# A change to a kernel

A Trainium2 kernel in raw Bass. Each change is traced through the code before it is run; then its result is given, and at the end why.

## The inputs

From the reference program:

~~~python
kernel_name = 'mk_xattn_ffn_d2_seqx_r8_34f4f8'
~~~

The reference program's inputs, by name, type and shape:

~~~text
x: float32 [64, 64, 256]
ctx_2048: float32 [64, 64, 256]
L0_xattn_w_in: float32 [192, 64]
L0_xattn_b_in: float32 [192]
L0_xattn_w_out: float32 [64, 64]
L0_xattn_b_out: float32 [64]
L0_xattn_w_ct: float32 [64, 64]
L0_xattn_b_ct: float32 [64]
L0_ffn_weight: float32 [256, 256]
L0_ffn_scale: float32 [256]
L1_xattn_Wq: float32 [64, 64]
L1_xattn_bq: float32 [64]
L1_xattn_Wk: float32 [64, 64]
L1_xattn_bk: float32 [64]
L1_xattn_Wv: float32 [64, 64]
L1_xattn_bv: float32 [64]
L1_xattn_Wo: float32 [64, 64]
L1_xattn_bo: float32 [64]
L1_ffn_w_up_q: int32 [1024, 256]
L1_ffn_w_up_scale: float32 [1024, 4]
L1_ffn_b_up: float32 [1024]
L1_ffn_w_up_lora_a: float32 [256, 16]
L1_ffn_w_up_lora_b: float32 [16, 1024]
L1_ffn_w_down_q: int32 [256, 1024]
L1_ffn_w_down_scale: float32 [256, 16]
L1_ffn_b_down: float32 [256]
L1_ffn_w_down_lora_a: float32 [1024, 16]
L1_ffn_w_down_lora_b: float32 [16, 256]
~~~

## The kernel

This version passes the check below. Parts that the changes do not touch are left out, as marked.

~~~python
import concourse.bass as bass
from concourse import mybir
from contextlib import ExitStack
BATCH = 64
CH = 64
T = 256
HEADS = 8
HD = CH // HEADS
BAND = 64
FF = 1024
RANK = 16
QBLOCK = 64
P = 128
PAIRS = BATCH // 2
HPP = 2 * HEADS
PARTS = 3
SPLIT_ROWS = PARTS * PARTS * HD
SHIFT_ROW = 96
LN_EPS = 1e-5
FFN_EPS = 1e-7
MAX_NORM = 0.99
OUTSIDE = -1.0e30
WIN = T // 2 + BAND
RING = 3
VALUES_AT = (3, 2)
X_CHUNKS = 4
EARLY = PAIRS // X_CHUNKS
FF0_RING = 4
FF0_LAG = (2, 2, 4)
SCORE_BANKS = 3
AHEAD = 3
MINUS_ONES = -(1.0 + 383 / 2 ** 16)
COPY_ROW = 72
def at(r, k, ring=RING):
    i, u = r
    t = u + k
    return (i + t // ring, t % ring)
def num(r, ring=RING):
    return r[0] * ring + r[1]
def active(r, ring=RING):
    return not isinstance(r[0], int) or 0 <= num(r, ring) < PAIRS
JOBS = {
    "A": [("q", AHEAD), ("heads1", -1), ("v", 2), ("max0", 1), ("heads0", 0)],
    "B": [("max1", 0), ("k", AHEAD), ("back", -1), ("out", -1), ("mix", -1)],
}
FIRST_FULL, LAST_FULL = 1, PAIRS - 1 - AHEAD
def job_order(layer, bank, name, pair):
    jobs = [j for j in JOBS[bank] if layer == 0 or j[0] != "mix"]
    place = [j[0] for j in jobs].index(name)
    r = at(pair, -jobs[place][1])
    if isinstance(r[0], int):
        if not active(pair):
            return None
        n = sum(0 <= q + d < PAIRS for q in range(-AHEAD, num(r)) for _, d in jobs)
        return n + sum(0 <= num(r) + d < PAIRS for _, d in jobs[:place])
    before = sum(0 <= q + d < PAIRS for q in range(-AHEAD, FIRST_FULL) for _, d in jobs)
    return num(r) * len(jobs) + (before - FIRST_FULL * len(jobs) + place)
def build(nc, a, out):
    fp32 = mybir.dt.float32
    bf16 = mybir.dt.bfloat16
    i32 = mybir.dt.int32
    ALU = mybir.AluOpType
    ACT = mybir.ActivationFunctionType
    AX = mybir.AxisListType
    x_dram = a["x"].rearrange("(n b) c t -> (b c) n t", b=2)
    ctx_dram = a["ctx"].rearrange("(n b) c t -> n (b c) t", b=2)
    out_dram = out.rearrange("(n b) c t -> (b c) n t", b=2)
    stack = ExitStack()
    with stack:
        def sb(name, shape, dt=fp32):
            return stack.enter_context(nc.sbuf_tensor(name, shape, dt))
        def sem(name):
            return stack.enter_context(nc.semaphore(name))
        X = sb("X", [P, PAIRS, T])
        ident = sb("ident", [P, P])
        ident16 = sb("ident16", [P, P], bf16)
        band16 = sb("band16", [P, 2 * WIN], bf16)
        rope = sb("rope", [P, 2, T])
        att_w = [sb("att_w0", [P, 5, P]), sb("att_w1", [P, 4, P])]
        att_b = [sb("att_b0", [P, 5]), sb("att_b1", [P, 4])]
        out_bias = sb("out_bias", [P, 2])
        ff0_w = sb("ff0_w", [P, 2, T])
        ff0_scale = sb("ff0_scale", [P, T])
        up_w = sb("up_w", [P, 2, FF])
        down_w = sb("down_w", [P, FF // P, T])
        up_b = sb("up_b", [P, FF // P])
        down_b = sb("down_b", [P, T])
        up_scale = sb("up_scale", [P, FF // P, T // QBLOCK])
        down_scale = sb("down_scale", [P, 2, FF // QBLOCK])
        stats = sb("stats", [P, PAIRS, 6])
        mean = sb("mean", [P, PAIRS])
        var = sb("var", [P, PAIRS])
        rstd = sb("rstd", [P, PAIRS])
        tmp = sb("tmp", [P, 4, PAIRS])
        sumsq = sb("sumsq", [P, PAIRS])
        gain = sb("gain", [P, PAIRS])
        Qs = sb("Qs", [P, RING, HPP, T], bf16)
        Ks = sb("Ks", [P, RING, HPP, T], bf16)
        probs = sb("probs", [P, 8, 2 * T])
        V = sb("V", [P, RING, 2, HPP, 32])
        xn = sb("xn", [P, RING, T])
        side = sb("side", [P, RING, T])
        Qp = sb("Qp", [P, RING, PARTS, T], bf16)
        Kp = sb("Kp", [P, RING, PARTS, T], bf16)
        q_rest = sb("q_rest", [P, RING, T])
        k_rest = sb("k_rest", [P, RING, T])
        rot = sb("rot", [P, 4, T])
        row_max = sb("row_max", [P, RING, HPP, 2])
        max_parts = sb("max_parts", [P, 2, PARTS, HPP], bf16)
        max_rest = sb("max_rest", [P, 2, HPP])
        max_rows = sb("max_rows", [PARTS * HPP, 2, P], bf16)
        heads_sb = sb("heads_sb", [P, 2, 2 * T])
        rcp = sb("rcp", [P, 2, HPP])
        normed = sb("normed", [P, RING, 2, P])
        mixed_in = sb("mixed_in", [P, T])
        relu_out = rot[:, 0, :]
        gated = rot[:, 1, :]
        band_raw = rot[:, :, :].rearrange("p a t -> p (a t)")[:, 0:2 * WIN]
        ff = sb("ff", [P, PAIRS, T])
        ff0_xT = [xn[:, 0, :], xn[:, 1, :], xn[:, 2, :], normed[:, 0, :, :].rearrange("p a b -> p (a b)")]
        ff0_xn = [q_rest[:, 0, :], q_rest[:, 1, :], q_rest[:, 2, :], k_rest[:, 0, :]]
        junk = k_rest[:, 1:3, :]
        xT = (Ks[:, 0:2, :, :].rearrange("p a h t -> p (a h t)").bitcast(fp32)[:, 0:4 * T * 2]
              .rearrange("p (a b t) -> p a b t", a=2, b=2))
        up_raw = ff[:, 0:FF // P, :].bitcast(i32)
        down_raw = ff[:, FF // P:2 * FF // P, :].rearrange("p (a b) t -> p a (b t)", a=2).bitcast(i32)
        lora = probs[0:RANK, :, :].rearrange("p h t -> p (h t)")
        lora_in = lora[:, 0:T + FF]
        lora_out = lora[:, T + FF:2 * (T + FF)]
        up_f = ff[:, 2 * FF // P:3 * FF // P, :]
        down_f = ff[:, 3 * FF // P:4 * FF // P, :].rearrange("p (a b) t -> p a (b t)", a=2)
        hidden = [Qs[:, 0:2, :, :].rearrange("p a h t -> p (a h t)").bitcast(fp32)
                  .rearrange("p (h t) -> p h t", h=FF // P), probs]
        bank = [stack.enter_context(nc.psum_tensor(f"bank{n}", [P, 512], fp32)) for n in range(8)]
        exp_bank, pv_bank = bank[2:4], bank[4]
        score_bank = [bank[0], bank[1], bank[5]]
        job_bank = {"A": bank[6], "B": bank[7]}
        max_bank = {b: job_bank[b][0:PARTS * HPP, 0:P // 2].bitcast(bf16) for b in "AB"}
        passed = sem("passed")
        weights0_in = sem("weights0_in")
        consts_in = sem("consts_in")
        rounded = sem("rounded")
        x_in = [sem(f"x_in{c}") for c in range(X_CHUNKS)]
        ffn_in = sem("ffn_in")
        stored = sem("stored")
        cleared_q = sem("cleared_q")
        cleared_k = sem("cleared_k")
        x_vec = sem("x_vec")
        prep_ps = sem("prep_ps")
        prep_read = sem("prep_read")
        dequant_up = sem("dequant_up")
        dequant_down = sem("dequant_down")
        ff0_scaled = sem("ff0_scaled")
        ln_vec = sem("ln_vec")
        ln_var = sem("ln_var")
        ln_std = sem("ln_std")
        ln_ready = sem("ln_ready")
        L = []
        for l in range(2):
            L.append({n: sem(f"L{l}_{n}") for n in (
                "xn_ready", "side_in0", "side_in1", "side_in2", "A_filled", "A_read", "B_filled", "B_read", "q_high", "k_high",
                "q_mid", "k_mid", "q_parts", "k_parts", "turned", "rot_mul", "rot_sum", "q_in0", "q_in1", "q_in2", "k_in0", "k_in1", "k_in2",
                "stack_in0", "stack_in1", "stack_in2", "scored", "maxed", "max_step0", "max_step1", "max_parts0", "max_parts1", "max_in0", "max_in1", "shifted", "exped",
                "masked", "mask_step", "pv_done", "heads_out", "rcp_done", "mixed", "relued", "gated")})
        f_xn = sem("f_xn")
        f_xT = sem("f_xT")
        f_xTs = sem("f_xTs")
        f_mm = sem("f_mm")
        f_sq = sem("f_sq")
        f_keep = sem("f_keep")
        f_norm = sem("f_norm")
        f_root = sem("f_root")
        f_tanh = sem("f_tanh")
        f_step = sem("f_step")
        f_upd = sem("f_upd")
        g_xn = sem("g_xn")
        g_xT = sem("g_xT")
        g_xTs = sem("g_xTs")
        g_bias = sem("g_bias")
        g_up = sem("g_up")
        g_relu = sem("g_relu")
        g_down = sem("g_down")
        g_upd = sem("g_upd")
        SCALE = float(HD) ** -0.5
        win_of = [WIN, T]
        start_of = [lambda blk: blk * BAND, lambda blk: 0]
        STACK_IN = PARTS * 16
        HB = FF // P
        CONSTS = 5
        PREP_JOBS = {-2: range(0, HB), -1: range(HB, 4 * HB)}
        PREP_READS = FF // P + 2
        PREP_BANKS = bank[2:5]
        JOBS_B = len(JOBS["B"]) * PAIRS
        FFN_LOADS = 10
        NORM_STEPS = 6
        CHUNK = 4
        chunk_xn = [xn[:, 0, :], xn[:, 1, :], side[:, 0, :], side[:, 1, :]]
        def bank_of(pair, h):
            return score_bank[(HPP * pair[1] + h) % SCORE_BANKS]
        def iterations(e, body, extra=None, last=True):
            for n in range(-AHEAD, RING):
                body((n // RING, n % RING))
                if extra:
                    extra(n)
            with e.Fori(1, (LAST_FULL + 1) // RING) as i:
                for u in range(RING):
                    body((i, u))
            for n in range((LAST_FULL + 1) // RING * RING, PAIRS + (1 if last else 0)):
                body((n // RING, n % RING))
                if extra:
                    extra(n)
        def ff0_steps(e, step, tail, norm=None):
# ... lines 213 to 221 left out
            if norm:
                norm()
            for n in range(PAIRS - FF0_RING, PAIRS + max(FF0_LAG)):
                step((n // FF0_RING, n % FF0_RING))
        def ff0_early(pair):
            return isinstance(pair[0], int) and num(pair, FF0_RING) < 2 * FF0_RING - FF0_LAG[0]
        def ff0_bank(pair):
            return bank[2 + (pair[1] % 2 if ff0_early(pair) else pair[1])]
        TAIL = ((PAIRS - 1) // RING, (PAIRS - 1) % RING)
        TAIL_NORM = PAIRS - CHUNK
        def wait_job(e, s, l, b, name, pair, what):
            n = job_order(l, b, name, pair)
            if n is not None:
                e.wait_ge(s[f"{b}_{what}"], n + 1)
        def wait_bank(e, s, l, b, name, pair):
            n = job_order(l, b, name, pair)
            if not (isinstance(n, int) and n == 0):
                e.wait_ge(s[f"{b}_read"], n)
        def wait_some(e, s, value):
            if not (isinstance(value, int) and value <= 0):
                e.wait_ge(s, value)
        def wait_apart(e, *waits):
            for w, v in waits:
                if v is not None and not (isinstance(v, int) and v <= 0):
                    e.wait_ge(w, v)
                    if not isinstance(v, int):
                        e.sem_inc(passed, 1)
        def job_wait(s, l, b, name, pair, what):
            n = job_order(l, b, name, pair)
            return s[f"{b}_{what}"], None if n is None else n + 1
        block = stack.enter_context(nc.Block())
        def sync_attention(e, l):
            s = L[l]
            q_stack, k_stack = Qs[:, :, :, :].tensor, Ks[:, :, :, :].tensor
            def load_side(pair):
                if not active(pair):
                    return
                if l == 0:
                    wait_apart(e, (s["gated"], num(pair) - RING + 1))
                else:
                    wait_apart(e, job_wait(s, l, "A", "v", at(pair, -RING), "filled"))
                e.dma_start(side[:, pair[1], :], ctx_dram[num(pair)]).then_inc(s[f"side_in{pair[1]}"], 16)
            n, slot = PARTS * HD, HPP * T
            row = RING * slot
            def lay_out(pair):
# ... lines 267 to 269 left out
                first = u * slot
                wait_apart(e, (s["q_parts"], num(pair) + 1), (s["shifted"], (num(pair) - RING + 1) * HPP))
                for j in range(PARTS):
                    dst = bass.AP(q_stack, first + j * row, [[PARTS * row, HD], [T, HPP], [1, T]])
                    e.dma_start(dst, Qp[:, u, j, :]).then_inc(s[f"q_in{u}"], 16)
                e.wait_ge(s["k_parts"], num(pair) + 1)
                for i in range(PARTS):
                    e.dma_start(Ks[COPY_ROW + i * HD:COPY_ROW + (i + 1) * HD, u, :, :],
                                Kp[:, u, i, :]).then_inc(s[f"k_in{u}"], 16)
            def replicate(pair):
                if not active(pair):
                    return
                u = pair[1]
                first = u * slot
                e.wait_ge(s[f"q_in{u}"], (pair[0] + 1) * PARTS * 16)
                for i in range(1, PARTS):
                    e.dma_start(Qs[i * n:(i + 1) * n, u, :, :], Qs[0:n, u, :, :]).then_inc(s[f"stack_in{u}"], 16)
                e.wait_ge(s[f"k_in{u}"], (pair[0] + 1) * PARTS * 16)
                e.dma_start(bass.AP(k_stack, first, [[row, SPLIT_ROWS], [1, slot]]),
                            bass.AP(k_stack, first + COPY_ROW * row, [[row, n], [0, PARTS], [1, slot]])
                            ).then_inc(s[f"stack_in{u}"], 16)
            def shift_rows(pair, half):
                if not active(pair):
                    return
                wait_job(e, s, l, *(("A", "max0"), ("B", "max1"))[half], pair, "read")
                e.dma_start(Qs[SHIFT_ROW:SHIFT_ROW + PARTS, pair[1], half * HEADS:(half + 1) * HEADS, :],
                            max_rows[:, half, :]).then_inc(s[f"max_in{half}"], 16)
            def iteration(r):
                load_side(at(r, AHEAD + 1 if l else 0))
                lay_out(at(r, 2))
                shift_rows(r, 1)
                replicate(at(r, 2))
                shift_rows(at(r, 1), 0)
            if l:
                load_side((0, 0))
            iterations(e, iteration)
        @block.sync
        def _(e):
            e.dma_start(att_w[0][:, :, :], a["att_w0"]).then_inc(weights0_in, 16)
            e.dma_start(att_b[0][:, :], a["att_b0"]).then_inc(weights0_in, 16)
            e.dma_start(ident[:, :], a["ident"]).then_inc(consts_in, 16)
            e.dma_start(band_raw, a["band"]).then_inc(consts_in, 16)
            e.dma_start(att_w[1][:, :, :], a["att_w1"]).then_inc(consts_in, 16)
            e.dma_start(att_b[1][:, :], a["att_b1"]).then_inc(consts_in, 16)
            e.dma_start(rope[:, :, :], a["rope"]).then_inc(consts_in, 16)
            e.wait_ge(cleared_q, 3)
            e.wait_ge(cleared_k, 2)
            sync_attention(e, 0)
            e.wait_ge(L[0]["B_read"], JOBS_B)
            sync_attention(e, 1)
            with e.Fori(0, PAIRS // CHUNK) as c:
                e.wait_ge(g_upd, c * CHUNK + CHUNK)
                e.dma_start(out_dram[:, bass.ds(c * CHUNK, CHUNK), :],
                            X[:, bass.ds(c * CHUNK, CHUNK), :]).then_inc(stored, 16)
            e.wait_ge(stored, PAIRS // CHUNK * 16)
        def tensor_attention(e, l, extra=None):
            s = L[l]
            w = att_w[l]
            WQ, WK, WV, WO = 0, 1, 2, 3
            win, start = win_of[l], start_of[l]
            def score_head(pair, h):
                if not active(pair):
                    return
                n = num(pair) * HPP + h
                if h == 0:
                    e.wait_ge(s[f"stack_in{pair[1]}"], (pair[0] + 1) * STACK_IN)
                wait_some(e, s["maxed"], n - SCORE_BANKS + 1)
                dst = bank_of(pair, h)
                if l == 0:
                    nc.tensor.matmul(dst[:, 0:2 * win], ident16[:, :], band16[:, :], start=True, stop=False)
                for blk in range(2):
                    last = nc.tensor.matmul(dst[:, blk * win:(blk + 1) * win],
                                            Qs[0:SHIFT_ROW, pair[1], h, blk * P:(blk + 1) * P],
                                            Ks[0:SHIFT_ROW, pair[1], h, start(blk):start(blk) + win],
                                            start=(l == 1), stop=(l == 1 or blk == 1))
                last.then_inc(s["scored"], 1)
            def shifted_head(pair, h):
                if not active(pair):
                    return
                n = num(pair) * HPP + h
                if h % HEADS == 0:
                    e.wait_ge(s[f"max_in{h // HEADS}"], (num(pair) + 1) * 16)
                wait_some(e, s["exped"], n - 1)
                dst = exp_bank[h % 2]
                for blk in range(2):
                    last = nc.tensor.matmul(dst[:, blk * win:(blk + 1) * win],
                                            Ks[:, pair[1], h, blk * P:(blk + 1) * P],
                                            Qs[:, pair[1], h, start(blk):start(blk) + win],
                                            start=True, stop=True)
                last.then_inc(s["shifted"], 1)
            def values_group(pair, g):
                if not active(pair):
                    return
                if l == 0:
                    e.wait_ge(s["masked"], num(pair) * 4 + g + 1)
                else:
                    e.wait_ge(s["exped"], num(pair) * HPP + 4 * g + 4)
                if g == 0:
                    wait_job(e, s, l, "A", "v", pair, "read")
                if g % 2 == 0:
                    wait_some(e, s["heads_out"], num(pair) * 2 + g // 2)
                dst = pv_bank
                for blk in range(2):
                    for j in range(4):
                        head = 4 * g + j
                        first = (g % 2) * T + start(blk)
                        last = nc.tensor.matmul(dst[32 * j:32 * j + 32, first:first + win],
                                                V[:, pair[1], blk, head, :],
                                                probs[:, head % 8, blk * win:(blk + 1) * win],
                                                start=(blk == 0), stop=(blk == 1), skip_group_check=True)
                last.then_inc(s["pv_done"], 1)
            def project(b, name, pair, weight, source, wait):
                if not active(pair):
                    return
                wait()
                wait_bank(e, s, l, b, name, pair)
                nc.tensor.matmul(job_bank[b][:, 0:T], w[:, weight, :], source,
                                 start=True, stop=True).then_inc(s[f"{b}_filled"], 1)
            def project_v(pair):
                if not active(pair):
                    return
                src = side if l else xn
                wait_bank(e, s, l, "A", "v", pair)
                for blk in range(2):
                    last = nc.tensor.matmul(job_bank["A"][:, blk * P:(blk + 1) * P],
                                            src[:, pair[1], blk * P:(blk + 1) * P], w[:, WV, :],
                                            start=True, stop=True)
                last.then_inc(s["A_filled"], 1)
            def turn_max(b, pair, half):
                if not active(pair):
                    return
                wait_apart(e, (s[f"{b}_read"], job_order(l, b, f"max{half}", pair)),
                        (s[f"max_parts{half}"], num(pair) + 1))
                nc.tensor.transpose(max_bank[b], max_parts[:, half, :, :].rearrange("p n h -> p (n h)"),
                                    ident16[:, :]).then_inc(s[f"{b}_filled"], 1)
            def turn_heads(pair, half):
                if not active(pair):
                    return
                wait_bank(e, s, l, "A", f"heads{half}", pair)
                e.wait_ge(s["heads_out"], num(pair) * 2 + half + 1)
                for blk in range(2):
                    for g in range(2):
                        last = nc.tensor.transpose(job_bank["A"][:, (blk * 2 + g) * P:(blk * 2 + g + 1) * P],
                                                   heads_sb[:, half, g * T + blk * P:g * T + (blk + 1) * P],
                                                   ident[:, :])
                last.then_inc(s["A_filled"], 1)
            def turn_back(pair):
                if not active(pair):
                    return
                wait_bank(e, s, l, "B", "back", pair)
                wait_job(e, s, l, "A", "heads1", pair, "read")
                for blk in range(2):
                    last = nc.tensor.transpose(job_bank["B"][:, blk * P:(blk + 1) * P],
                                               normed[:, pair[1], blk, :], ident[:, :])
                last.then_inc(s["B_filled"], 1)
# ... lines 425 to 429 left out
            def iteration(r):
                p1, p2, p3, m1 = at(r, 1), at(r, 2), at(r, AHEAD), at(r, -1)
                for h in range(HPP):
                    if h == 3:
                        turn_max("B", r, 1)
# ... lines 435 to 459 left out
                    if h % 4 == VALUES_AT[l]:
                        values_group(m1 if h < 4 else r, (h // 4 - 1) % 4)
            iterations(e, iteration, extra and (lambda n: extra(e, n)), last=False)
            return tail
        def tensor_prepare(e, n):
# ... lines 465 to 473 left out
            for job in PREP_JOBS[n]:
# ... lines 475 to 477 left out
                if job % 4 == 0:
                    wait_some(e, prep_read, job // 4 - 2)
                dst = PREP_BANKS[job // 4 % 3][:, job % 4 * P:(job % 4 + 1) * P]
                if which == "down":
                    nc.tensor.matmul(dst, down_f[:, blk, hb * P:(hb + 1) * P], ident[:, :], start=True, stop=False)
                    nc.tensor.matmul(dst, lora_in[:, T + hb * P:T + (hb + 1) * P],
                                     lora_out[:, FF + blk * P:FF + (blk + 1) * P],
                                     start=False, stop=True).then_inc(prep_ps, 1)
                else:
                    nc.tensor.matmul(dst, up_f[:, hb, blk * P:(blk + 1) * P], ident[:, :], start=True, stop=False)
                    nc.tensor.matmul(dst, lora_in[:, blk * P:(blk + 1) * P], lora_out[:, hb * P:(hb + 1) * P],
                                     start=False, stop=True).then_inc(prep_ps, 1)
            if n == -1:
                wait_some(e, prep_read, HB - 2)
                for l in range(2):
                    nc.tensor.matmul(PREP_BANKS[HB % 3][:, l:l + 1], att_w[l][:, 3, :], att_b[l][:, 2:3],
                                     start=True, stop=True).then_inc(prep_ps, 1)
                e.wait_ge(prep_read, PREP_READS)
        @block.tensor
        def _(e):
            e.wait_ge(weights0_in, 2 * 16)
            tail = tensor_attention(e, 0, tensor_prepare)
            def ff0(pair):
                n, u = num(pair, FF0_RING), pair[1]
                if active(pair, FF0_RING):
                    e.wait_ge(f_xn, n + 1)
                    wait_some(e, f_xTs, n - 1)
                    for blk in range(2):
                        last = nc.tensor.transpose(bank[u % 2][:, blk * P:(blk + 1) * P],
                                                   ff0_xn[u][:, blk * P:(blk + 1) * P], ident[:, :])
                    last.then_inc(f_xT, 1)
                late = at(pair, -FF0_LAG[0], FF0_RING)
                n, u = num(late, FF0_RING), late[1]
                if active(late, FF0_RING):
                    e.wait_ge(f_xTs, n + 1)
                    wait_some(e, f_keep, n - 1 if ff0_early(late) else n - FF0_RING + 1)
                    for blk in range(2):
                        last = nc.tensor.matmul(ff0_bank(late)[:, 0:T], ff0_xT[u][:, blk * P:(blk + 1) * P],
                                                ff0_w[:, blk, :], start=(blk == 0), stop=(blk == 1))
                    last.then_inc(f_mm, 1)
            e.wait_ge(L[0]["maxed"], PAIRS * HPP)
            e.wait_ge(L[0]["exped"], PAIRS * HPP)
            e.wait_ge(ff0_scaled, 2)
            ff0_steps(e, ff0, tail)
            e.wait_ge(f_keep, PAIRS)
            tail = tensor_attention(e, 1)
            def turn_chunk(c, cu):
                for j in range(CHUNK):
                    e.wait_ge(g_xn, c * CHUNK + j + 1)
                    if j == 0:
                        wait_some(e, g_xTs, 2 * c)
                    for blk in range(2):
                        last = nc.tensor.transpose(bank[blk][:, j * P:(j + 1) * P],
                                                   chunk_xn[j][:, blk * P:(blk + 1) * P], ident[:, :])
                    last.then_inc(g_xT, 1)
            def up_chunk(c, cu, beside={}):
                e.wait_ge(g_xTs, 2 * c + 2)
                for hb in range(HB):
                    if hb in beside:
                        beside[hb]()
                    wait_some(e, g_relu, HB * c + hb - 1)
                    for blk in range(2):
                        last = nc.tensor.matmul(bank[2 + hb % 2][:, :], up_w[:, blk, hb * P:(hb + 1) * P],
                                                xT[:, cu, blk, :], start=(blk == 0), stop=(blk == 1))
                    last.then_inc(g_up, 1)
            def down_chunk(c, cu):
                e.wait_ge(g_relu, HB * c + HB)
                for j in range(CHUNK):
                    wait_some(e, g_upd, CHUNK * c + j - 1)
                    for hb in range(HB):
                        last = nc.tensor.matmul(bank[4 + j % 2][:, 0:T],
                                                hidden[cu][:, hb, j * P:(j + 1) * P], down_w[:, hb, :],
                                                start=(hb == 0), stop=(hb == HB - 1))
                    last.then_inc(g_down, 1)
            e.wait_ge(L[1]["maxed"], PAIRS * HPP)
            e.wait_ge(L[1]["exped"], PAIRS * HPP)
            turn_chunk(0, 0)
            up_chunk(0, 0, tail)
# ... lines 556 to 566 left out
        def scalar_attention(e, l, extra=None):
            s = L[l]
            b = att_b[l]
            win, start = win_of[l], start_of[l]
            def exp_head(pair, h):
                if not active(pair):
                    return
                n = num(pair) * HPP + h
                e.wait_ge(s["shifted"], n + 1)
                if h % 4 == 0:
                    wait_some(e, s["pv_done"], num(pair) * 4 + h // 4 - 1)
                nc.scalar.activation(probs[:, h % 8, 0:2 * win], exp_bank[h % 2][:, 0:2 * win], ACT.Exp,
                                     scale=SCALE).then_inc(s["exped"], 1)
            def high_part(bk, name, pair, parts, column):
                if not active(pair):
# ... lines 582 to 593 left out
            def turn_rows(bk, name, pair, n, column):
                if not active(pair):
                    return
                wait_job(e, s, l, bk, name, pair, "filled")
                wait_some(e, s["rot_sum"], num(pair) * 2 - 1 + n)
                half = P // 2
                for here, there in ((slice(0, half), slice(half, P)), (slice(half, P), slice(0, half))):
                    nc.scalar.activation(rot[here, 2 * n + 1, :], job_bank[bk][there, 0:T], ACT.Identity,
                                         bias=b[there, column:column + 1]).then_inc(s["turned"], 1)
            def values_out(pair):
                if not active(pair):
                    return
                wait_job(e, s, l, "A", "v", pair, "filled")
                wait_some(e, s["pv_done"], (num(pair) - RING + 1) * 4)
                nc.scalar.activation(V[:, pair[1], :, :, 0:HD].rearrange("p b h d -> p (b h) d"),
                                     job_bank["A"][:, 0:2 * P].rearrange("p (n d) -> p n d", d=HD),
                                     ACT.Copy).then_inc(s["A_read"], 1)
            def heads_out(pair, half):
                if not active(pair):
                    return
                e.wait_ge(s["pv_done"], num(pair) * 4 + 2 * half + 2)
                wait_job(e, s, l, "A", f"heads{half}", at(pair, -1), "filled")
                nc.scalar.activation(heads_sb[:, half, :], pv_bank[:, :],
                                     ACT.Copy).then_inc(s["heads_out"], 1)
            def max_out(bk, pair, half):
                if not active(pair):
                    return
                wait_job(e, s, l, bk, f"max{half}", pair, "filled")
                wait_some(e, s[f"max_in{half}"], num(pair) * 16)
                nc.scalar.activation(max_rows[:, half, :], max_bank[bk], ACT.Copy).then_inc(s[f"{bk}_read"], 1)
            def back_out(pair):
                if not active(pair):
                    return
                wait_job(e, s, l, "B", "back", pair, "filled")
                nc.scalar.activation(mixed_in[:, :], job_bank["B"][:, 0:T], ACT.Copy).then_inc(s["B_read"], 1)
            def relu(pair):
                if not active(pair):
                    return
                wait_job(e, s, l, "B", "out", pair, "filled")
                wait_some(e, s["gated"], num(pair))
                nc.scalar.activation(relu_out, job_bank["B"][:, 0:T], ACT.Relu,
                                     bias=out_bias[:, 0:1]).then_inc(s["B_read"], 1)
# ... lines 636 to 638 left out
            def iteration(r):
                p1, p2, p3, m1 = at(r, 1), at(r, 2), at(r, AHEAD), at(r, -1)
                for h in range(HPP):
                    if h == 2 and l == 0:
                        high_part("A", "q", p3, Qp, 0)
# ... lines 644 to 667 left out
                    exp_head(r, h)
            iterations(e, iteration, extra and (lambda n: extra(e, n)), last=False)
            return tail
        def scalar_sqrt(first, end):
            nc.scalar.activation(rstd[:, first:end], var[:, first:end], ACT.Sqrt).then_inc(ln_std, 1)
        def scalar_edges(e, n):
            if n == 0:
                e.wait_ge(ln_var, 6)
                scalar_sqrt(EARLY, PAIRS)
            if n == TAIL_NORM + 1:
                e.wait_ge(ln_var, 7)
                scalar_sqrt(0, TAIL_NORM)
        def scalar_loads(e):
            e.dma_start(ff0_w[:, :, :], a["ff0_w"].rearrange("(b p) n -> p b n", p=P)).then_inc(ffn_in, 16)
            e.dma_start(ff0_scale[:, :], a["ff0_scale"].partition_broadcast(P)).then_inc(ffn_in, 16)
            e.dma_start(down_b[:, :], a["down_b"].partition_broadcast(P)).then_inc(ffn_in, 16)
            e.dma_start(up_b[:, :], a["up_b"]).then_inc(ffn_in, 16)
            e.dma_start(up_raw, a["up_q"].rearrange("(b p) n -> p b n", p=P)).then_inc(ffn_in, 16)
            e.dma_start(up_scale[:, :, :], a["up_scale"].rearrange("(b p) n -> p b n", p=P)).then_inc(ffn_in, 16)
            e.dma_start(down_raw, a["down_q"].rearrange("(b p) n -> p b n", p=P)).then_inc(ffn_in, 16)
            e.dma_start(down_scale[:, :, :],
                        a["down_scale"].rearrange("(b p) n -> p b n", p=P)).then_inc(ffn_in, 16)
            e.dma_start(lora_in, a["lora_in"]).then_inc(ffn_in, 16)
            e.dma_start(lora_out, a["lora_out"]).then_inc(ffn_in, 16)
        def scalar_prepare(e, n):
            if n == -AHEAD:
                e.wait_ge(consts_in, CONSTS * 16)
                nc.scalar.activation(ident16[:, :], ident[:, :], ACT.Copy).then_inc(rounded, 1)
                nc.scalar.activation(band16[:, :], band_raw, ACT.Copy).then_inc(rounded, 1)
            if n in PREP_JOBS:
                for b in range(PREP_JOBS[n].start // 4, PREP_JOBS[n].stop // 4):
                    e.wait_ge(prep_ps, 4 * b + 4)
                    if b < HB // 2:
                        dst = down_w[:, 2 * b:2 * b + 2, :].rearrange("p h t -> p (h t)")
                    else:
                        dst = up_w[:, (b - HB // 2) // 2, b % 2 * 4 * P:(b % 2 + 1) * 4 * P]
                    nc.scalar.activation(dst, PREP_BANKS[b % 3][:, :], ACT.Copy).then_inc(prep_read, 1)
            if n == -1:
                e.wait_ge(prep_ps, 4 * HB + 2)
# ... lines 707 to 716 left out
        def _(e):
# ... lines 718 to 740 left out
            def norm():
                e.wait_ge(ln_var, 4)
                scalar_sqrt(TAIL_NORM, PAIRS)
# ... lines 744 to 751 left out
            def turn_out(c, cu):
                e.wait_ge(g_xT, CHUNK * c + CHUNK)
                wait_some(e, g_up, HB * c - HB)
                for blk in range(2):
                    nc.scalar.activation(xT[:, cu, blk, :], bank[blk][:, :], ACT.Copy).then_inc(g_xTs, 1)
            def relu_chunk(c, cu, beside={}):
                wait_some(e, g_down, CHUNK * c - CHUNK)
                for hb in range(HB):
                    if hb in beside:
                        beside[hb]()
                    e.wait_ge(g_up, HB * c + hb + 1)
                    nc.scalar.activation(hidden[cu][:, hb, :], bank[2 + hb % 2][:, :], ACT.Relu,
                                         bias=up_b[:, hb:hb + 1]).then_inc(g_relu, 1)
# ... lines 765 to 770 left out
            with e.Fori(1, PAIRS // CHUNK // 2) as i:
# ... lines 772 to 774 left out
                relu_chunk(i * 2 + 1, 1)
        def dequantise(e, engine, dst, raw, scale, blocks, signal):
            e.wait_ge(ffn_in, FFN_LOADS * 16)
            engine.tensor_scalar(dst, raw, 7.5, None, ALU.subtract).then_inc(signal, 1)
            e.wait_ge(signal, 1)
            flat = dst.rearrange("p a b -> p (a b)").rearrange("p (s q) -> p s q", q=QBLOCK)
            engine.tensor_tensor(flat, flat, scale[:, :, :].rearrange("p a s -> p (a s)").unsqueeze(2)
                                 .broadcast_to([P, blocks, QBLOCK]), ALU.mult).then_inc(signal, 1)
        def split_max(e, engine, s, l, pair, half):
            if not active(pair):
                return
            src = row_max[:, pair[1], half * HEADS:(half + 1) * HEADS, :].rearrange("p h b -> p (h b)")
            step, done = s[f"max_step{half}"], num(pair) * PARTS
            parts, rest = max_parts[:, half, :, :], max_rest[:, half, :]
            wait_apart(e, (s["maxed"], num(pair) * HPP + HEADS * (half + 1)),
                       job_wait(s, l, *(("A", "max0"), ("B", "max1"))[half], at(pair, -1), "filled"))
            engine.tensor_scalar(parts[:, 0, :], src, 1.0, None, ALU.mult).then_inc(step, 1)
# ... lines 792 to 798 left out
        def vector_stats(e, pair_value, signal=None):
            nc.vector.bn_stats(stats[:, pair_value, :], X[:, pair_value, :]).then_inc(signal or ln_vec, 1)
        def vector_norm(e, round_, first, end, vec, base):
            c = slice(first, end)
            e.wait_ge(vec, base)
            me, mo = stats[:, c, 1], stats[:, c, 4]
            nc.vector.tensor_tensor(tmp[:, 0, c], me, mo, ALU.add).then_inc(vec, 1)
            nc.vector.tensor_tensor(tmp[:, 1, c], me, mo, ALU.subtract).then_inc(vec, 1)
            nc.vector.tensor_tensor(tmp[:, 2, c], stats[:, c, 2], stats[:, c, 5], ALU.add).then_inc(vec, 1)
            e.wait_ge(vec, base + 3)
            nc.vector.tensor_scalar(mean[:, c], tmp[:, 0, c], 0.5, None, ALU.mult).then_inc(vec, 1)
            nc.vector.scalar_tensor_tensor(out=tmp[:, 3, c], in0=tmp[:, 1, c], scalar=0.25, in1=tmp[:, 1, c],
                                           op0=ALU.mult, op1=ALU.mult).then_inc(vec, 1)
            nc.vector.tensor_scalar(tmp[:, 2, c], tmp[:, 2, c], 1.0 / T, LN_EPS, ALU.mult,
                                    ALU.add).then_inc(vec, 1)
            e.wait_ge(vec, base + NORM_STEPS)
            nc.vector.tensor_tensor(var[:, c], tmp[:, 2, c], tmp[:, 3, c], ALU.add).then_inc(ln_var, 1)
            e.wait_ge(ln_std, round_)
            nc.vector.reciprocal(rstd[:, c], rstd[:, c]).then_inc(ln_ready, 1)
            e.wait_ge(ln_ready, round_)
        def vector_prepare(e, n):
            if n == -AHEAD:
                dequantise(e, nc.vector, down_f, down_raw, down_scale, 2 * FF // QBLOCK, dequant_down)
            c = n + AHEAD + 1
            if c < X_CHUNKS:
                e.wait_ge(x_in[c], 16)
                for pair in range(c * EARLY, (c + 1) * EARLY):
                    vector_stats(e, pair, x_vec)
            if n == TAIL_NORM + 1:
                vector_norm(e, 3, 0, TAIL_NORM, ln_vec, n)
            if n == 0:
                vector_norm(e, 2, EARLY, PAIRS, x_vec, PAIRS + NORM_STEPS)
        def ff0_update(e, part):
            pairs = range(part * EARLY, (part + 1) * EARLY)
            for n in pairs:
                nc.vector.scalar_tensor_tensor(out=X[:, n, :], in0=ff[:, n, :], scalar=gain[:, n:n + 1],
                                               in1=X[:, n, :], op0=ALU.mult, op1=ALU.add).then_inc(f_upd, 1)
            for n in pairs:
                e.wait_ge(f_upd, n + 1)
                vector_stats(e, n)
        def vector_edges(e, n):
            if n == TAIL_NORM + 1:
                vector_norm(e, 7, 0, TAIL_NORM, ln_vec, 2 * PAIRS + 4 * NORM_STEPS + n)
            if n > 0:
                return
            part = n + AHEAD + 1
            if part < PAIRS // EARLY:
                ff0_update(e, part)
            if n == 0:
                vector_norm(e, 6, EARLY, PAIRS, ln_vec, 2 * PAIRS + 3 * NORM_STEPS)
        def vector_apply(pair_value, dst, signal):
            nc.vector.tensor_scalar(dst, X[:, pair_value, :], mean[:, bass.ds(pair_value, 1)],
                                    rstd[:, bass.ds(pair_value, 1)], ALU.subtract, ALU.mult).then_inc(signal, 1)
        def vector_attention(e, l, extra=None):
            s = L[l]
            b = att_b[l]
            win = win_of[l]
            def apply(pair):
                if not active(pair):
                    return
                if l == 0:
                    wait_job(e, s, l, "A", "v", at(pair, -RING), "filled")
                else:
                    wait_job(e, s, l, "A", "q", at(pair, -RING), "filled")
                vector_apply(num(pair), xn[:, pair[1], :], s["xn_ready"])
            def maximum(pair, h):
                if not active(pair):
                    return
                if h % HEADS == 0:
                    wait_job(e, s, l, *(("A", "max0"), ("B", "max1"))[h // HEADS], at(pair, -RING), "filled")
                e.wait_ge(s["scored"], num(pair) * HPP + h + 1)
                nc.vector.tensor_reduce(row_max[:, pair[1], h, :],
                                        bank_of(pair, h)[:, 0:2 * win].rearrange("p (b k) -> p b k", b=2),
                                        AX.X, ALU.max).then_inc(s["maxed"], 1)
            def rest_of(bk, name, pair, parts, rest, column):
                if not active(pair):
                    return
                e.wait_ge(s[f"{name}_high"], num(pair) + 1)
                wait_some(e, s[f"{name}_parts"], num(pair) - RING + 1)
                nc.vector.scalar_tensor_tensor(out=rest[:, pair[1], :], in0=job_bank[bk][:, 0:T],
                                               scalar=b[:, column:column + 1], in1=parts[:, pair[1], 0, :],
                                               op0=ALU.add, op1=ALU.subtract).then_inc(s[f"{bk}_read"], 1)
            def rotate(bk, name, pair, n, column):
                if not active(pair):
                    return
                e.wait_ge(s["turned"], num(pair) * 4 + 2 * n + 2)
                wait_some(e, s["rot_sum"], num(pair) * 2 - 1 + n)
                nc.vector.scalar_tensor_tensor(out=rot[:, 2 * n, :], in0=job_bank[bk][:, 0:T],
                                               scalar=b[:, column:column + 1], in1=rope[:, 0, :],
                                               op0=ALU.add, op1=ALU.mult).then_inc(s[f"{bk}_read"], 1)
            def normalise(pair, half):
                if not active(pair):
                    return
                wait_job(e, s, l, "A", f"heads{half}", pair, "filled")
                turned = job_bank["A"][:, :].rearrange("p (n c) -> p n c", c=32)
                nc.vector.reciprocal(rcp[:, half, :], turned[:, :, HD]).then_inc(s["rcp_done"], 1)
                e.wait_ge(s["rcp_done"], num(pair) * 2 + half + 1)
                wait_job(e, s, l, "B", "back", at(pair, -RING), "filled")
                nc.vector.tensor_tensor(
                    normed[:, pair[1], :, half * CH:(half + 1) * CH].rearrange("p b (h d) -> p b h d", d=HD),
                    turned[:, :, 0:HD].rearrange("p (b h) d -> p b h d", b=2),
                    rcp[:, half, :].rearrange("p (b h) -> p b h", b=2).unsqueeze(3)
                    .broadcast_to([P, 2, HEADS, HD]),
                    ALU.mult).then_inc(s["A_read"], 1)
            def update(pair):
                if not active(pair):
                    return
                last = "mix" if l == 0 else "out"
                wait_job(e, s, l, "B", last, pair, "filled")
                bias = b[:, 4:5] if l == 0 else out_bias[:, 1:2]
                nc.vector.scalar_tensor_tensor(out=X[:, num(pair), :], in0=job_bank["B"][:, 0:T], scalar=bias,
                                               in1=X[:, num(pair), :], op0=ALU.add,
                                               op1=ALU.add).then_inc(s["B_read"], 1)
                wait_job(e, s, l, "B", last, pair, "read")
                vector_stats(e, num(pair))
            tail = {3: lambda: normalise(TAIL, 1), 8: lambda: update(TAIL)}
            def iteration(r):
                p1, p3, m1 = at(r, 1), at(r, AHEAD), at(r, -1)
                for h in range(HPP):
                    if h == 5:
                        normalise(m1, 1)
                    if h == 6:
                        apply(at(r, AHEAD + 1))
                    if h == (14, 10)[l]:
                        update(m1)
                    if h == 14:
                        normalise(r, 0)
                    maximum(p1, h)
                    if h == 2 and l == 1:
                        rotate("A", "q", p3, 0, 0)
                    if h == 5 and l == 1:
                        rotate("B", "k", p3, 1, 1)
                    if h == 2 and l == 0:
                        rest_of("A", "q", p3, Qp, q_rest, 0)
                    if h == 4 and l == 0:
                        rest_of("B", "k", p3, Kp, k_rest, 1)
                    if l == 0 and h in (0, HEADS):
                        split_max(e, nc.vector, s, l, p1 if h else r, 1 - h // HEADS)
            apply((0, 0))
            iterations(e, iteration, extra and (lambda n: extra(e, n)), last=False)
            return tail
        @block.vector
        def _(e):
# ... lines 942 to 948 left out
            def ff0(pair):
                n, u = num(pair, FF0_RING), pair[1]
                if active(pair, FF0_RING):
                    wait_some(e, f_xT, n - FF0_RING + 1)
                    vector_apply(n, ff0_xn[u], f_xn)
                late = at(pair, -FF0_LAG[2], FF0_RING)
                n, u = num(late, FF0_RING), late[1]
                if active(late, FF0_RING):
                    e.wait_ge(f_sq, n + 1)
                    nc.vector.tensor_copy(ff[:, n, :], ff0_bank(late)[:, 0:T]).then_inc(f_keep, 1)
            ff0_steps(e, ff0, tail, lambda: vector_norm(e, 4, TAIL_NORM, PAIRS, ln_vec, PAIRS + NORM_STEPS))
            e.wait_ge(f_root, 1)
            nc.vector.tensor_scalar(tmp[:, 1, :], tmp[:, 0, :], FFN_EPS, None, ALU.max).then_inc(f_norm, 1)
            e.wait_ge(f_norm, 1)
            nc.vector.tensor_scalar(tmp[:, 3, :], tmp[:, 1, :], FFN_EPS, None, ALU.add).then_inc(f_step, 1)
            e.wait_ge(f_step, 1)
            nc.vector.reciprocal(tmp[:, 3, :], tmp[:, 3, :]).then_inc(f_step, 1)
# ... lines 966 to 970 left out
            e.wait_ge(f_step, 4)
            nc.vector.tensor_scalar(tmp[:, 1, :], tmp[:, 1, :], FFN_EPS, None, ALU.max).then_inc(f_step, 1)
            e.wait_ge(f_step, 5)
            nc.vector.reciprocal(tmp[:, 3, :], tmp[:, 1, :]).then_inc(f_step, 1)
# ... lines 975 to 983 left out
            def norm_chunk(c):
                for j in range(CHUNK):
                    wait_some(e, g_xT, (c - 1) * CHUNK + j + 1)
                    vector_apply(c * CHUNK + j, chunk_xn[j], g_xn)
            def update_chunk(c):
                for j in range(CHUNK):
                    e.wait_ge(g_down, c * CHUNK + j + 1)
                    e.wait_ge(g_bias, c * CHUNK + j + 1)
                    nc.vector.tensor_tensor(X[:, c * CHUNK + j, :], bank[4 + j % 2][:, 0:T],
                                            X[:, c * CHUNK + j, :], ALU.add).then_inc(g_upd, 1)
            norm_chunk(0)
            for step in tail.values():
# ... lines 996 to 1003 left out
        def pool_attention(e, l, extra=None):
# ... lines 1005 to 1024 left out
            def rot_sum(bk, name, pair, n, rest):
                if not active(pair):
                    return
                e.wait_ge(s["turned"], num(pair) * 4 + 2 * n + 2)
                nc.gpsimd.tensor_tensor(rot[:, 2 * n + 1, :], rot[:, 2 * n + 1, :], rope[:, 1, :],
                                        ALU.mult).then_inc(s["rot_mul"], 1)
                wait_job(e, s, l, bk, name, pair, "read")
                e.wait_ge(s["rot_mul"], num(pair) * 2 + n + 1)
                wait_some(e, s[f"{name}_parts"], num(pair) - RING + 1)
                nc.gpsimd.tensor_tensor(rest[:, pair[1], :], rot[:, 2 * n, :], rot[:, 2 * n + 1, :],
                                        ALU.add).then_inc(s["rot_sum"], 1)
            def mask_group(pair, g):
                if not active(pair):
                    return
                wait_apart(e, (s["exped"], num(pair) * HPP + 4 * g + 4))
                first = (g % 2) * 4
                half = P // 2
                def keep(blk, lo, width, base, sign):
                    part = probs[:, first:first + 4, blk * WIN + lo:blk * WIN + lo + width]
                    return nc.gpsimd.affine_select(out=part, in_=part, compare_op=ALU.is_ge, fill=0.0, base=base,
                                                   pattern=[[0, 4], [-sign, width]], channel_multiplier=sign)
                keep(0, 0, half, BAND, -1).then_inc(s["mask_step"], 1)
# ... lines 1047 to 1050 left out
            def gate(pair):
                if not active(pair):
                    return
                wait_job(e, s, l, "B", "out", pair, "read")
                e.wait_ge(s[f"side_in{pair[1]}"], (pair[0] + 1) * 16)
                wait_job(e, s, l, "B", "mix", at(pair, -1), "filled")
                nc.gpsimd.tensor_tensor(gated, relu_out, side[:, pair[1], :],
                                        ALU.mult).then_inc(s["gated"], 1)
# ... lines 1059 to 1076 left out
        def pool_prepare(e, n):
            if n != -AHEAD:
                return
            dequantise(e, nc.gpsimd, up_f, up_raw, up_scale, HB * T // QBLOCK, dequant_up)
            for blk in range(2):
                nc.gpsimd.tensor_tensor(ff0_w[:, blk, :], ff0_w[:, blk, :], ff0_scale[:, :],
                                        ALU.mult).then_inc(ff0_scaled, 1)
        @block.gpsimd
        def _(e):
# ... lines 1086 to 1096 left out
            def add_bias(c):
                for j in range(CHUNK):
                    e.wait_ge(g_xn, c * CHUNK + j + 1)
                    nc.gpsimd.tensor_tensor(X[:, c * CHUNK + j, :], X[:, c * CHUNK + j, :], down_b[:, :],
                                            ALU.add).then_inc(g_bias, 1)
            with e.Fori(0, PAIRS // CHUNK) as c:
                add_bias(c)
def _bd(m):
    import numpy as np
    z = np.zeros_like(m)
    return np.block([[m, z], [z, m]])
def _layouts(i):
# ... lines 1109 to 1123 left out
    rope = np.tile(np.repeat(cs, HEADS, axis=0), (2, 1, 1))
    q = np.arange(P)[:, None]
    k = np.arange(WIN)[None, :]
    band = np.concatenate([np.where(abs((q + b * P) - (k + b * BAND)) <= BAND, 0.0, OUTSIDE) for b in range(2)], 1)
    c = np.ascontiguousarray
    def spread(per_sequence):
        m = per_sequence.reshape(2, HD, HEADS, *per_sequence.shape[1:])
        return m.swapaxes(0, 1).reshape(P, *per_sequence.shape[1:])
    w0 = [spread(_bd(w).T).T if n < 2 else _bd(w) for n, w in enumerate(w0)]
    w1 = [spread(_bd(w).T).T if n < 2 else _bd(w) for n, w in enumerate(w1)]
    b0 = [spread(np.tile(b, 2)) if n < 2 else np.tile(b, 2) for n, b in enumerate(b0)]
    b1 = [spread(np.tile(b, 2)) if n < 2 else np.tile(b, 2) for n, b in enumerate(b1)]
# ... lines 1136 to 1149 left out
def kernel(**inputs):
    import numpy as np
    import concourse.bacc as bacc
    from concourse.bass_utils import run_bass_kernel_spmd
    nc = bacc.Bacc("TRN2", target_bir_lowering=False, num_devices=1)
    arrays, aps = {}, {}
    for name, value in _layouts(inputs).items():
        value = np.ascontiguousarray(value)
        arrays[f"in_{name}"] = value
        aps[name] = nc.dram_tensor(f"in_{name}", value.shape, mybir.dt.from_np(value.dtype),
                                   kind="ExternalInput").ap()
    out = nc.dram_tensor("out", (BATCH, CH, T), mybir.dt.float32, kind="ExternalOutput").ap()
# ... lines 1162 to 1165 left out
~~~

## The check

Each version is built for the chip and then run in the instruction-level simulator with its race detector on. The run must end, and the outputs must be finite and agree with the reference within bounds. A version can fail by a data race, a semaphore race, a deadlock, NaN or inf, wrong values, a read of memory that it has not written, or a refusal by the build. The simulator fills memory that was never written with NaN and refuses most reads of bytes that still belong to an earlier tile. The race detector takes semaphore waits and drains, with what follows from them, as order. Queue order serves between TensorE's matmuls and transposes, except in the row-tile case below; on another engine it does not order a compute instruction's write after an earlier compute instruction's read, whatever the distance. It also counts as data races, when nothing orders them, two engines on one PSUM bank and 32-partition quadrant, reads included; two matmuls from different row tiles of one tiling mode into one bank and quadrant; and two Pool instructions in which different Q7 cores both read or both write the same 16 partitions, the cores being counted from each operand's start partition. A wait on an engine's compute instruction covers its earlier compute instructions. Most reads of SBUF or PSUM bytes last written under another tensor's name are refused, padding included.

## Change 1, to the kernel above

~~~diff
--- before.py
+++ after.py
@@ -335,13 +335,11 @@
                     e.wait_ge(s[f"stack_in{pair[1]}"], (pair[0] + 1) * STACK_IN)
                 wait_some(e, s["maxed"], n - SCORE_BANKS + 1)
                 dst = bank_of(pair, h)
-                if l == 0:
-                    nc.tensor.matmul(dst[:, 0:2 * win], ident16[:, :], band16[:, :], start=True, stop=False)
                 for blk in range(2):
                     last = nc.tensor.matmul(dst[:, blk * win:(blk + 1) * win],
                                             Qs[0:SHIFT_ROW, pair[1], h, blk * P:(blk + 1) * P],
                                             Ks[0:SHIFT_ROW, pair[1], h, start(blk):start(blk) + win],
-                                            start=(l == 1), stop=(l == 1 or blk == 1))
+                                            start=True, stop=True)
                 last.then_inc(s["scored"], 1)
             def shifted_head(pair, h):
                 if not active(pair):
@@ -866,7 +864,16 @@
                     return
                 if h % HEADS == 0:
                     wait_job(e, s, l, *(("A", "max0"), ("B", "max1"))[h // HEADS], at(pair, -RING), "filled")
-                e.wait_ge(s["scored"], num(pair) * HPP + h + 1)
+                wait_apart(e, (s["scored"], num(pair) * HPP + h + 1))
+                if l == 0:
+                    for blk in range(2):
+                        part = slice(blk * win, (blk + 1) * win)
+                        last = nc.vector.tensor_tensor_reduce(out=bank_of(pair, h)[:, part], in0=bank_of(pair, h)[:, part],
+                                                              in1=band16[:, part], scale=1.0, scalar=OUTSIDE,
+                                                              op0=ALU.add, op1=ALU.max,
+                                                              accum_out=row_max[:, pair[1], h, blk:blk + 1])
+                    last.then_inc(s["maxed"], 1)
+                    return
                 nc.vector.tensor_reduce(row_max[:, pair[1], h, :],
                                         bank_of(pair, h)[:, 0:2 * win].rearrange("p (b k) -> p b k", b=2),
                                         AX.X, ALU.max).then_inc(s["maxed"], 1)
~~~

### Trace

1. The diff, in order.
   - Hunk 1, `score_head`: the layer 0 matmul of `ident16` with `band16` into `dst[:, 0:2*win]` goes. The two score matmuls take `start=True, stop=True` in both layers. Banks touched: 0, 1 and 5.
   - Hunk 2a, `maximum`: the wait on `scored` goes through `wait_apart`, which adds `sem_inc(passed, 1)` when the value is a loop expression.
   - Hunk 2b, `maximum`, layer 0: two `tensor_tensor_reduce` calls replace one `tensor_reduce`. Each reads and writes 192 columns of the score bank, reads `band16`, and writes one column of `row_max`. Only the second increments `maxed`.

2. The matmul flags. WIN = 128 + 64 = 192, so block 0 writes columns 0:192 and block 1 columns 192:384 of a 512-column bank. Does the second `start=True` damage the first block? The Trainium skill's PSUM page says that `first_mm` clears the written-bits of the bank and quadrants but not the data, and each block is a complete group here. Block 0 has already finished accumulating, so its values stay. Both blocks write 128 partitions, so every element of 0:384 is defined before it is read. Without the removed matmul nothing else needed accumulation. The removed block carried no wait and no increment.

3. Is anyone else relying on the band in PSUM? `shifted_head` recomputes scores into `exp_bank` without it, and `mask_group` masks `probs` afterwards. Only `maximum` reads banks 0, 1 and 5 during attention. The band is therefore needed only in `row_max`, where it is now added by Vector.

4. Values. The new instruction computes score + band and reduces by max from seed -1.0e30. In-band entries add bf16 0.0 and remain the score. Out-of-band entries become about -1e30. Every query row has in-band keys: row q of block 0 covers keys near q, and block 1 starts at key `start(1)` = 64 with q + 128 against k + 64. The maximum is then the in-band score, above the seed. Scale 1.0 changes nothing. The earlier form summed the same 0 or -1e30 in fp32, so `row_max` agrees to rounding. Column order: `row_max[:, u, h, blk:blk+1]` gives block 0 and block 1 the same places as the former `(b k)` reduction over X.

5. Operand legality. `in0` and `out` are fp32 in PSUM, `in1` is bf16 in SBUF, `accum_out` is fp32 `[P, 1]` in SBUF. One PSUM tensor input is within the limit of one per Vector instruction, and the PSUM write has a 4-byte dtype. Shapes are `[128, 192]` on all three. Only one tensor input is in SBUF, so different start quadrants between two SBUF inputs cannot arise; all start at partition 0. The Trainium skill does not say which `op1` values this instruction accepts; nothing printed refuses max.

6. Who writes `band16` before Vector reads it? `scalar_prepare` at n = -3 writes it with `.then_inc(rounded, 1)`. Vector has no printed wait on `rounded`. The first Vector read is at n = -1, where p1 = pair 0, after `scored` >= 1. That increment comes from TensorE. TensorE formerly read `band16` itself at the same point, so its ordering on `rounded` must lie ahead of `score_head`. The likely place, in `tensor_prepare` or the unprinted part of `tensor_attention`, is left out. The diff removes no wait. A TensorE wait ahead of the score matmul carries through `scored` to Vector. The write and the read are under the same name, `band16`, and no later write to it is printed.

7. Bank reuse, first trips. Heads n = 0, 1, 2 use banks 0, 1, 5; `wait_some(maxed, n - 2)` gives values -2, -1, 0 and emits no wait. Head 3 uses bank 0 again (3 % 3) and waits `maxed` >= 1, which is the second instruction of head 0. A wait on that covers the first one too. So TensorE does not touch bank 0 while either Vector instruction is active.
   A middle trip: pair 10 is (3, 1), h = 5, n = 165. `bank_of` uses (16*1 + 5) % 3 = 0 and 165 % 3 = 0, so they agree since 48 is a multiple of 3. TensorE waits `maxed` >= 163, i.e. head 162 done, also bank 0.
   Last head: n = 511, wait `maxed` >= 509, head 508, and 508 % 3 = 1 = 511 % 3.

8. Vector now writes PSUM, which is new. Can that write fall unordered after Vector's own earlier read or write of the bank? Head n waits `scored` >= n + 1. TensorE issued head n after `maxed` >= n - 2, which is head n - 3 complete. The chain Vector(n-3), TensorE(n), Vector(n) is closed by semaphores. Within one head the two instructions touch 0:192 and 192:384 and two different `row_max` columns, so they need no order between them.

9. `row_max` reuse. The former reader of slot u is `split_max` for pair - 3. At h = 0 and h = 8 `maximum` waits for job max0 or max1 at pair - 3 to be filled, and that transpose waits for `max_parts`, whose producers follow the read. This stands ahead of all 16 writes of a half. The reader side: `split_max` waits `maxed` >= num*16 + 8*(half+1), reached by the second instruction of head 7 or 15, covering all earlier ones. The Vector read-after-write thus has a real wait.

10. The semaphores. `maxed` gains exactly one per head: 16 * 32 = 512, matching `e.wait_ge(L[0]["maxed"], PAIRS * HPP)`. The early `return` skips only the old reduction, so there is no double count. In `wait_apart`, integer trips wait as before, as n + 1 is at least 1. Loop trips add to `passed`: i from 1 to 8, 3 bodies, 16 heads, 384 per layer and 768 in both. Does an increment race with a wait? No printed line waits on `passed`, and Vector already increments it in `split_max`. The Trainium skill does not state a semaphore ceiling.

11. Deadlock. Vector waits for the same `scored` values at the same places, and TensorE for the same `maxed` values. No new edge is added, only a longer Vector instruction.

12. After the layer. ff0 writes banks 0 and 1 only after `maxed` >= 512, so the Vector writes are complete. Layer 1 has the same flags as before and keeps `tensor_reduce` over 2*256 columns; its first three heads come behind that wait as well.

13. Weighing. No fault was followed to failure. The riskiest new access is Vector's read-modify-write of the score bank, closed by `wait_some(e, s["maxed"], n - SCORE_BANKS + 1)` together with the wait on `scored`. Next is the `band16` read, which depends on an unprinted TensorE wait that the old matmul also needed. The remaining doubt is whether the builder takes add/max in this fused instruction. The forecast is a pass.

Verdict before the run: it passes the check (chance of passing: 77 in 100).

### Result

The version passed the check. It also gave the right result on a Trainium2 chip.

## Why change 1 passed

A near version failed with a data race:

~~~text
RaceCondition: Single-core race (core 0)
WRITE(unused) without proper synchronization with prior op WRITE(unused) which is DVE instruction #43, but this WRITE is only synchronized with DVE instructions through #32.
Prior Instruction I-7972 : DVE TENSOR_TENSOR_REDUCE_ADD_MAX wait:S[L0_scored]>=1 out=[dt.bfloat16@unused_set:[[192, 128], [1, 192]], dt.float32@row_max_set:[[96, 128], [1, 1]]] in=[dt.float32@bank0_set:[[512, 128], [1, 192]], dt.bfloat16@band16_set:[[384, 128], [1, 192]], -1000000000000000000000000000000, 1] isa_opcode=174 verify=True op_name=TENSOR_TENSOR_REDUCE_ADD_MAX rd1_en=True subdim=0 shape=CustomDveShape.TTSS imm2=0.0 row=1 perf_max=0 stateful=False 
[cut]
~~~

From that version to this one:

~~~diff
--- before.py
+++ after.py
@@ -114,5 +114,4 @@
         normed = sb("normed", [P, RING, 2, P])
         mixed_in = sb("mixed_in", [P, T])
-        unused = sb("unused", [P, WIN], bf16)
         relu_out = rot[:, 0, :]
         gated = rot[:, 1, :]
@@ -870,5 +869,5 @@
                     for blk in range(2):
                         part = slice(blk * win, (blk + 1) * win)
-                        last = nc.vector.tensor_tensor_reduce(out=unused[:, :], in0=bank_of(pair, h)[:, part],
+                        last = nc.vector.tensor_tensor_reduce(out=bank_of(pair, h)[:, part], in0=bank_of(pair, h)[:, part],
                                                               in1=band16[:, part], scale=1.0, scalar=OUTSIDE,
                                                               op0=ALU.add, op1=ALU.max,
~~~

The easiest break is the elementwise output of the two `tensor_tensor_reduce` calls. They stand in `for blk in range(2)` with no wait between them, and only the second increments `maxed`.

`out=bank_of(pair, h)[:, part]` keeps them safe. `part` gives columns 0:192 and 192:384, so the two writes of a head are disjoint. Across heads a bank returns every third head. TensorE passes `wait_some(e, s["maxed"], n - SCORE_BANKS + 1)` before refilling it, and Vector then waits for `scored` >= n + 1. Each write over old bytes therefore has a semaphore chain behind it.

The near version wrote `out=unused[:, :]`, one 192-column bf16 scratch buffer, for every block and head. Its message names WRITE(unused) after WRITE(unused), the prior one being DVE instruction #43, with order only through #32. The prior instruction has `wait:S[L0_scored]>=1` and reads the first 192 columns of bank0, so it is block 0 of head 0. The later writer is not printed; it is likely block 1 of that head.

The deciding rule comes from the check and the message: Vector queue order does not order two writes to the same bytes. That nobody reads `unused` did not excuse it.

The trace in hindsight. The forecast was right, and step 8 decided it: the chain Vector(n-3), TensorE(n), Vector(n), plus the disjoint ranges 0:192 and 192:384 within a head. Step 7's numbers recount correctly: waits 163 and 509, heads 162 and 508.

Step 11 is false in "only a longer Vector instruction": each layer 0 head now has two Vector instructions in place of one. Its finding of no new wait edge stands.

Step 6 rested on a guess about an unprinted TensorE wait on `rounded`; step 9 leaned on `split_max` lines left out. The pass settles both for the race detector, and also step 5's doubt whether the builder takes add with max. The chip run gave the right result.

To carry over. When a reduction is replaced by a fused Vector instruction that also writes an elementwise output, trace that output as a real write even if nothing reads it. Check that consecutive instructions write disjoint bytes, or that a semaphore chain or an explicit drain lies between two writes of the same bytes.
